# Image patches and text tokens through two attention layers with residuals

A Trainium2 kernel in raw Bass, and a series of changes to it. Each change is traced through the code, then its result is given.

`make_plan` lists the events of all eight images with their dependencies, and `ORDER` holds the resulting sequence for each engine. `build` emits one instruction stream per engine by walking its sequence, after a setup part that loads and folds weights. Patches arrive in the slots of `X`, are transposed on the tensor engine into banks, copied to `XT` by the scalar engine and multiplied with the folded convolution weights `Wf`. The streams are ordered by semaphores alone, among them DMA counts such as `w_loaded`, `fold_loaded` and `x_loaded`, setup counts such as `setup_g`, and the pair `bank_done` and `bank_free` for each bank. The second attention layer splits its queries and keys into bf16 parts, passes them through `scratch` in DRAM and reloads them into `stack`, whose memory serves as `stage` during setup.

## The inputs

The reference program's inputs, by name, type and shape:

~~~text
x: float32 [8, 518, 518, 3]
txt: float32 [8, 77, 128]
L0_tok_conv_w: float32 [16, 16, 15, 128]
L0_tok_conv_b: float32 [128]
L0_tok_gamma: float32 [128]
L0_tok_beta: float32 [128]
L0_tok_dense_w: float32 [128, 128]
L0_tok_dense_b: float32 [128]
L0_attn_W_in: float32 [128, 1536]
L0_attn_b_in: float32 [1536]
L0_attn_W_out: float32 [512, 128]
L0_attn_b_out: float32 [128]
L0_ffn_pos_w: float32 [128, 1, 3]
L0_ffn_pos_b: float32 [128]
L0_ffn_qkv_w: float32 [384, 128]
L0_ffn_qkv_b: float32 [384]
L0_ffn_wo_w: float32 [128, 128]
L0_ffn_wo_b: float32 [128]
~~~

## The kernel

This version passes the check below. Parts that the changes do not touch are left out, as marked.

~~~python
from contextlib import ExitStack
import concourse.bass as bass
from concourse import mybir
B, IMG, CH = 8, 518, 3
P, D = 16, 128
G = (IMG - P) // P + 1
TXT = 77
L = G * G + TXT
NT = (L + 127) // 128
NPT = G * G // 128
LP = NT * 128
LAST = L - (NT - 1) * 128
U = P + 2
UV = U * CH
KU = 2 * UV
NK = U // 2
HA, DK = 8, 64
NP = HA // 2
HF, DF = 8, 16
TOK_EPS, EPS = 1e-3, 1e-5
NEG = -2.0 ** 127
FAR = -2.0 ** 100
MASK = -1.0e9
SHIFTS = [(1, 1), (1, 0), (1, 2), (0, 1), (2, 1)]
Q_PARTS = [0, 0, 1, 1, 0, 2, 1, 2]
K_PARTS = [0, 1, 0, 1, 2, 0, 2, 1]
class Heap:
    def __init__(self, items=()):
        self.items = sorted(items)
    def push(self, item):
        a, lo, hi = self.items, 0, len(self.items)
        while lo < hi:
            mid = (lo + hi) // 2
            if a[mid] < item:
                lo = mid + 1
            else:
                hi = mid
        a.insert(lo, item)
    def pop(self):
        return self.items.pop(0)
    def __bool__(self):
        return bool(self.items)
    def first(self):
        return self.items[0]
HALF = 512
MAIN = 2 * HALF
TAIL = L - MAIN
TILES = HF * NT
BATCH = 4
BATCHES = TILES // BATCH
SLOTS = BATCH + 1
X_SLOTS = 2
STACKS = 3
QUARTER = TILES // 4
PB_SLOTS = 4
PT_SLOTS = 4
BANKS = 3
WG = [list(range(g, min(g + 4, NT))) for g in range(0, NT, 4)]
def pieces(i):
    width = min(128 * (i + 1), L)
    return [(a, min(a + HALF, width)) for a in range(0, width, HALF)]
def groups(i):
    return [[(k, hh) for k in range(i + 1)[2 * g:2 * g + 2] for hh in range(2)] for g in range((i + 2) // 2)]
def last_turn(i, j):
    return min(2 * j + 1, len(groups(i)) - 1)
def x_slot(c, i):
    return 0 if i == 0 else 1 + (c * (NPT - 1) + i - 1) % X_SLOTS
UNIT = [(c, p, i) for c in range(B) for p in range(NP) for i in range(NT)]
FILL = [(*u, j) for u in UNIT for j in range(len(pieces(u[2])))]
WIDE = [f for f in FILL if f[3] < 2]
TURNED = [(*u, g) for u in UNIT for g in range(len(groups(u[2])))]
UNIT_NO, FILL_NO, WIDE_NO, TURNED_NO = ({e: n for n, e in enumerate(x)} for x in (UNIT, FILL, WIDE, TURNED))
OTHER = [(c, i) for c in range(B) for i in range(1, NPT)]
STEP = 6.3
IMAGE = TILES * STEP
class Plan:
    def __init__(self):
        self.events, self.later, self.bank_of, self.use_of = {}, {}, {}, {}
    def add(self, engine, us, due, event, *behind, opens=None, closes=None, lag=0.12, long=False):
        assert event not in self.events, event
        self.events[event] = [engine, us, due, list(behind), opens, closes, lag, long]
    def arrange(self):
# ... lines 83 to 99 left out
        while done < len(events):
# ... lines 101 to 147 left out
            if soon:
                times.append(soon.first()[0])
            while tick and tick.first() <= now + 1e-9:
                tick.pop()
            if tick:
                times.append(tick.first())
            times = [t for t in times if t > now + 1e-9]
            assert times or done == len(events)
# ... lines 156 to 158 left out
def make_plan():
    plan = Plan()
    add = plan.add
    def group(event, us, due, evac, evac_us, *behind, evac_engine="ACT", evac_behind=()):
        add("PE", us, due, event, *behind, *evac_behind, opens=event)
        add(evac_engine, evac_us, due + 1.0, evac, event, *evac_behind, closes=event)
    for c in range(B):
        s0 = c * IMAGE
        c0 = s0 - IMAGE
        t0 = c0 - 30 * STEP
        for i in range(NPT):
            due = t0 + i * 3.0 * STEP
            if i == 0:
                prior = [("turn_x", c - 1, 0, 2)] if c else []
            else:
                n = OTHER.index((c, i)) - X_SLOTS
                prior = [("turn_x", *OTHER[n], 2)] if n >= 0 else []
            add("SP", 0.9, due - 60, ("load_x", c, i), *prior, lag=5.0)
            for j, ks in enumerate(WG):
                group(("turn_x", c, i, j), 0.16 * len(ks), due, ("copy_x", c, i, j), 0.15 + 0.11 * len(ks),
                      ("load_x", c, i), *([("turn_x", c, i, j - 1)] if j else []), evac_behind=[("conv", c, i - 1, j)] if i else [("conv", c - 1, NPT - 1, j)] if c else [])
            for j, ks in enumerate(WG):
                add("PE", 0.31 * len(ks), due + 2, ("conv", c, i, j), ("copy_x", c, i, j),
                    *([("conv", c, i, j - 1)] if j else [("turn_z", c - 1, i // 4)] if c else []), opens=("conv", c, i), closes=(j == 2), long=True)
            add("ACT", 0.27, due + 3, ("copy_y", c, i), ("conv", c, i, 2),
                *([("turn_z", c - 1, i // 4)] if c else []), closes=("conv", c, i))
            add("DVE", 0.45, due + 4, ("stat_t", c, i), ("copy_y", c, i))
        due = t0 + 25 * STEP
        add("DVE", 0.2, due, ("var_t", c), *[("stat_t", c, i) for i in range(NPT)])
        add("ACT", 0.45, due, ("ln_t", c), ("var_t", c))
# ... lines 189 to 191 left out
        for g in range(2):
# ... lines 193 to 196 left out
            add("POOL", 1.25, due + 4, ("bias_h", c, g), ("copy_h", c, g))
        add("SP", 0.1, due, ("load_txt", c), *([("add_res", c - 1, 2)] if c else []), lag=3.0)
        for i in range(NT):
            add("DVE", 0.45, due + 5, ("stat_1", c, i), ("bias_h", c, i // 4) if i < NPT else ("load_txt", c))
# ... lines 201 to 203 left out
        for i in range(NT):
            add("POOL", 0.38, due + 6, ("normal_1", c, i), ("newton_1", c), *[("dense", c, g) for g in range(2)],
                *([("turn_2", c - 1, i // 4)] if c else []))
        for g, ts in enumerate(WG):
            group(("turn_1", c, g), 0.16 * len(ts), due + 7, ("copy_1", c, g), 0.15 + 0.11 * len(ts),
                  *[("normal_1", c, i) for i in ts],
# ... lines 210 to 214 left out
        def fill_due(n):
            return c0 + 1 * STEP + n * pace
        last_fill = [f for f in fills if f[1] == NP - 1][-1]
        for p in range(NP):
# ... lines 219 to 236 left out
            for n in mine:
# ... lines 238 to 262 left out
                if diagonal:
                    J = j
# ... lines 265 to 329 left out
            def tile(back):
                return ((n - back) // TILES, (n - back) % TILES)
# ... lines 332 to 378 left out
PLAN = make_plan()
ORDER = PLAN.arrange()
NTH = {}
# ... lines 382 to 386 left out
def nth(*event):
    return NTH[event]
def image_tile(c, t, back):
    return (c * TILES + t - back) // TILES, (c * TILES + t - back) % TILES
def build(nc, x, txt, conv_w, conv_b, gamma, beta, dense_w, dense_b, W_in, b_in, W_out, b_out,
          pos_w, pos_b, qkv_w, qkv_b, wo_w, wo_b, out):
    f32, bf16 = mybir.dt.float32, mybir.dt.bfloat16
    ALU = mybir.AluOpType
    ACT = mybir.ActivationFunctionType
    AX = mybir.AxisListType
    ctx = ExitStack()
    with ctx:
        def sb(name, shape, dt=f32):
            return ctx.enter_context(nc.sbuf_tensor(name, shape, dt))
        def sem(name):
            return ctx.enter_context(nc.semaphore(name))
# ... lines 403 to 415 left out
        WT = sb("WT", [D, 4, D])
        X = sb("X", [128, 1 + X_SLOTS, U * UV])
        XT = sb("XT", [128, NK * 128])
        Wp = sb("Wp", [D, 2, 3, 2 * DK])
        HN = sb("HN", [128, NPT, D])
        H = sb("H", [128, NT, D])
# ... lines 422 to 424 left out
        PB = sb("PB", [128, PB_SLOTS, 2, HALF])
        PBt = sb("PBt", [128, 2, TAIL])
        PTc = sb("PTc", [128, PT_SLOTS, HALF])
        OT = sb("OT", [128, NP, LP])
# ... lines 429 to 432 left out
        A = sb("A", [128, 3, L])
        E1 = sb("E1", [128, 2, L])
        PT = sb("PT", [128, SLOTS, LP])
        VF_W = NT * HF * (DF + 1)
# ... lines 437 to 449 left out
        gaps = sb("gaps", [128, 2, 2, 2])
        fix = sb("fix", [128, 2, 2, 2])
        rowsum = sb("rowsum", [128, 2, 3, 2])
        sums = sb("sums", [128, 2, 2, 2])
        rinv = sb("rinv", [128, 2, 2])
        top = sb("top", [128, 3, 16])
        negtop = sb("negtop", [128, 3])
        stage = stack[:, :, :, :, :].rearrange("p n a h t -> p (n a h t)").bitcast(f32)
        fold = stage[:, 0:5 * NK * D].rearrange("p (s t d) -> p s t d", s=5, t=NK)
        rawT = stage[:, 0:4 * D].rearrange("p (s d) -> p s d", s=4)
        dW = A[:, 0, 0:D]
        columns = E1[:, :, :].rearrange("p a t -> p (a t)")[:, 0:6 * 128].rearrange("p (s n) -> p s n", s=6)
        Vp = qk[:, 2, :].rearrange("p (t d) -> p t d", t=NT)
        parts = OT[:, :, :].rearrange("p a t -> p (a t)")[:, 0:3 * LP].bitcast(bf16).rearrange(
            "p (a s t) -> p a s t", a=2, s=3)
        qkf = qk[:, 0:2, :]
        zT = X1[:, :, :].rearrange("p t d -> p (t d)")
        Oc = x2T[:, :].rearrange("p (t d) -> p t d", t=NT)
        OcT = xpT
        LN = {"t": 0, "1": 1, "2": 2}
        def Vf_of(rows, k, h):
            o = (k * HF + h) * (DF + 1)
            return Vf[0:rows, o:o + 32]
        def chunk(c, p, i, j):
            if j == 2:
                return PBt[:, :, :]
            a, z = pieces(i)[j]
            return PB[:, WIDE_NO[c, p, i, j] % PB_SLOTS, :, 0:z - a]
        def span(g):
            return slice(HALF * g, min(HALF * g + HALF, LP))
        logit_ps = ctx.enter_context(nc.psum_tensor("logit_ps", [128, 3 * HALF], f32))
        score_ps = ctx.enter_context(nc.psum_tensor("score_ps", [128, 2 * HALF], f32))
        bank_ps = [ctx.enter_context(nc.psum_tensor(f"bank_ps{b}", [128, HALF], f32)) for b in range(BANKS)]
        score_v = score_ps[:, :].rearrange("p (h n) -> p h n", h=2)
        scratch = nc.dram_tensor("qk_parts", (2, 2, 3, D, LP), bf16, kind="Internal").ap()
        w_loaded = sem("w_loaded")
        fold_loaded = sem("fold_loaded")
        zeroed = sem("zeroed")
        cleared = sem("cleared")
        consts = sem("consts")
        setup_v = sem("setup_v")
        setup_g = sem("setup_g")
        setup_pe = sem("setup_pe")
        setup_done = sem("setup_done")
# ... lines 494 to 537 left out
        def bank(group):
            return bank_ps[PLAN.bank_of[group]]
        def claim(group):
            b, use = PLAN.bank_of[group], PLAN.use_of[group]
            if use > 0:
                nc.tensor.wait_ge(bank_free[b], use)
            return bank_ps[b]
        def done(group):
            return bank_done[PLAN.bank_of[group]]
        def free(group):
            return bank_free[PLAN.bank_of[group]]
        def filled(eng, group):
            eng.wait_ge(bank_done[PLAN.bank_of[group]], PLAN.use_of[group] + 1)
            return bank_ps[PLAN.bank_of[group]]
        def copied(eng, *of):
            for b in range(BANKS):
                uses = [PLAN.use_of[group] + 1 for group in of if PLAN.bank_of[group] == b]
                if uses:
                    eng.wait_ge(bank_free[b], max(uses))
        conv_v = conv_w.rearrange("h w c d -> w c h d")
        FIRST_LOADS, ALL_LOADS = 16, 18
        ctx.enter_context(nc.allow_non_contiguous_dma(reason="columns of biases, once"))
        block = ctx.enter_context(nc.Block())
        @block.sync
        def _(sp):
            def load(dst, src):
                sp.dma_start(dst, src).then_inc(w_loaded, 16)
            load(dW, dense_w)
            load(cols[:, 0:1], gamma.rearrange("(p o) -> p o", o=1))
            load(cols[:, 1:2], beta.rearrange("(p o) -> p o", o=1))
            load(cols[:, 2:5], pos_w.rearrange("p o k -> p (o k)"))
            load(cols[:, 5:6], pos_b.rearrange("(p o) -> p o", o=1))
            load(fqkv[:, :], qkv_b.rearrange("(s p) -> p s", p=D))
            for dst, src in ((dbB, dense_b), (boutB, b_out), (woB, wo_b)):
                load(dst[:, :], src.rearrange("(o n) -> o n", o=1).broadcast_to((128, D)))
            for hh in range(2):
                for s in range(3):
                    load(bqkv[DK * hh:DK * hh + DK, :, s],
                         b_in.rearrange("(p h s d) -> h s d p", p=NP, h=2, s=3)[hh, s])
            load(Wo1[:, :, :], W_out.rearrange("(t p) n -> p t n", p=128))
            sp.wait_ge(zeroed, 2)
            for s, (du, dv) in enumerate(SHIFTS):
                for par in range(2):
                    ph0 = (par - du) % 2
                    t0 = (ph0 + du) // 2
                    for c in range(CH):
                        first = par * UV + dv * CH + c
                        sp.dma_start(fold[first:first + CH * (P - 1) + 1:CH, s, t0:t0 + P // 2, :],
                                     conv_v[:, CH * s + c, ph0::2, :]).then_inc(fold_loaded, 16)
            sp.dma_start(Wf[KU:KU + 1, 0, :], conv_b.rearrange("(o n) -> o n", o=1)).then_inc(fold_loaded, 16)
            x_flat = x.rearrange("b h w c -> b (h w c)")
            win_v = W_in.rearrange("c (p h s d) -> p s c h d", p=NP, h=2, s=3)
            def patches(b, row, rows, j0, j1, e0):
                start = x_flat[b].offset + (row * IMG * CH + j0 * P * CH - CH + e0)
                return bass.AP(x.tensor, start, [[P * CH, j1 - j0], [IMG * CH, rows], [1, UV - e0]])
            sp.wait_ge(cleared, 6)
            first_raw = True
            for e in ORDER["SP"]:
                event, c, *of = e
                if event == "load_x":
                    i, = of
                    s = x_slot(c, i)
                    if i == 0 and c > 0:
                        filled(sp, ("turn_x", c - 1, 0, 2))
                    elif i > 0 and OTHER.index((c, i)) >= X_SLOTS:
                        filled(sp, ("turn_x", *OTHER[OTHER.index((c, i)) - X_SLOTS], 2))
                    for r in range(4):
                        row = P * (4 * i + r) - 1
                        u0 = 1 if row < 0 else 0
                        dst = X[32 * r:32 * r + 32, s, :].rearrange("p (u e) -> p u e", u=U)
                        sp.dma_start(dst[1:G, u0:U, :], patches(c, row + u0, U - u0, 1, G, 0)
                                     ).then_inc(x_loaded[s], 16)
                        sp.dma_start(dst[0:1, u0:U, CH:UV], patches(c, row + u0, U - u0, 0, 1, CH)
                                     ).then_inc(x_loaded[s], 16)
                elif event == "load_txt":
                    if c > 0:
                        copied(sp, ("res", c - 1, 2))
                    sp.dma_start(H[0:TXT, NT - 1, :], txt[c]).then_inc(txt_loaded, 16)
                elif event == "load_w":
                    p, = of
                    n = c * NP + p
                    if n >= 2:
                        c2, p2 = divmod(n - 2, NP)
                        for s in range(3):
                            for g in range(3):
                                filled(sp, ("proj", c2, p2, s, g))
                    for s in range(3):
                        sp.dma_start(Wp[:, n % 2, s, :].rearrange("c (h d) -> c h d", h=2), win_v[p, s]
                                     ).then_inc(wp_loaded[n % 2], 16)
                elif event == "save":
                    sp.wait_ge(split_done, nth("split3", c, 0))
                    sp.wait_ge(split_done, nth("split3", c, 1))
                    if c >= 2:
                        n = 4 * (c - 2) + 3
                        sp.wait_ge(stacked[n % STACKS], 256 * (n // STACKS + 1))
                    for a in range(2):
                        sp.dma_start(scratch[c % 2, a].rearrange("s d t -> d s t"), parts[:, a]).then_inc(saved, 16)
                elif event == "stack":
                    quarter, = of
                    n = 4 * c + quarter
                    hs = slice(HF // 4 * quarter, HF // 4 * quarter + HF // 4)
                    sp.wait_ge(saved, 32 * (c + 1))
                    if n >= STACKS:
                        c0, q0 = divmod(n - STACKS, 4)
                        sp.wait_ge(logit_done, nth("logits", c0, QUARTER * (q0 + 1) - 1))
                    else:
                        sp.wait_ge(setup_pe, 2)
                    for a, which in enumerate((Q_PARTS, K_PARTS)):
                        for r, s in enumerate(which):
                            sp.dma_start(stack[DF * r:DF * r + DF, n % STACKS, a, :, :],
                                         scratch[c % 2, a, s].rearrange("(h d) t -> d h t", h=HF)[:, hs, :]
                                         ).then_inc(stacked[n % STACKS], 16)
                elif event == "store":
                    copied(sp, *[("outp", c, g) for g in range(3)])
                    sp.dma_start(out[c, 0:NPT * 128, :].rearrange("(t p) d -> p t d", p=128),
                                 H1[:, c % 2, 0:NPT, :]).then_inc(stored[c % 2], 16)
                    sp.dma_start(out[c, NPT * 128:L, :], H1[0:LAST, c % 2, NT - 1, :]).then_inc(stored[c % 2], 16)
                if first_raw and event == "load_w" and (c, *of) == (0, 0):
                    first_raw = False
                    sp.wait_ge(setup_g, 4)
                    load(rawT[:, 0:3, :], qkv_w.rearrange("(s p) n -> p s n", p=128))
                    load(rawT[:, 3, :], wo_w)
            for half in range(2):
                sp.wait_ge(stored[half], B // 2 * 32)
        @block.gpsimd
        def _(pool):
            nc.gpsimd.memset(stage[:, 0:5 * NK * D], 0.0).then_inc(zeroed, 1)
            nc.gpsimd.memset(Wf[:, 0, :], 0.0).then_inc(zeroed, 1)
            pool.wait_ge(zeroed, 2)
            nc.gpsimd.memset(ident[:, :], 0.0).then_inc(cleared, 1)
            nc.gpsimd.memset(mask_b[:, :], 0.0).then_inc(cleared, 1)
            nc.gpsimd.memset(X[:, :, :], 0.0).then_inc(cleared, 1)
            nc.gpsimd.memset(H[:, NT - 1, :], 0.0).then_inc(cleared, 1)
            nc.gpsimd.memset(xpT[:, :], 0.0).then_inc(cleared, 1)
            nc.gpsimd.memset(Vf[:, :], 1.0).then_inc(cleared, 1)
            nc.gpsimd.memset(XT[:, 0:128], 1.0).then_inc(cleared, 1)
            pool.wait_ge(cleared, 7)
            nc.gpsimd.affine_select(out=ident[:, :], in_=ident[:, :], compare_op=ALU.not_equal, fill=1.0,
                                    base=0, pattern=[[-1, 128]], channel_multiplier=1).then_inc(consts, 1)
            nc.gpsimd.affine_select(out=mask_b[:, :], in_=mask_b[:, :], compare_op=ALU.is_ge, fill=MASK,
                                    base=0, pattern=[[-1, 128]], channel_multiplier=1).then_inc(consts, 1)
            pool.wait_ge(consts, 2)
            nc.gpsimd.tensor_copy(ident_b[:, :], ident[:, :]).then_inc(consts, 1)
            pool.wait_ge(fold_loaded, 16 * 31)
            nc.gpsimd.tensor_tensor(Wf[0:KU], fold[0:KU, 0], fold[0:KU, 1], ALU.add).then_inc(setup_g, 1)
            for s in range(2, 5):
                pool.wait_ge(setup_g, s - 1)
                nc.gpsimd.tensor_tensor(Wf[0:KU], Wf[0:KU], fold[0:KU, s], ALU.add).then_inc(setup_g, 1)
            pool.wait_ge(setup_g, 4)
            pool.wait_ge(setup_done, 4)
            small = [0]
            def settle(ins):
                ins.then_inc(total_g, 1)
                small[0] += 1
                pool.wait_ge(total_g, small[0])
            def rows_of(tile_row):
                return tile_row.unsqueeze(1)
            for e in ORDER["POOL"]:
                event, c, *of = e
                if event in ("normal_t", "normal_1", "normal_2"):
                    i, = of
                    k = LN[event[-1]]
                    pool.wait_ge(rstd_known[k], nth("newton_" + event[-1], c))
                    if event == "normal_1" and i == 0:
                        for g in range(2):
                            filled(pool, ("dense", c, g))
                    src = HN[:, i, :] if k == 0 else H[:, i, :] if k == 1 else H1[:, c % 2, i, :]
                    dst = HN[:, i, :] if k == 0 else X1[:, i, :]
                    nc.gpsimd.tensor_scalar(dst, src, rstd[:, k, i:i + 1], shift[:, k, i:i + 1], ALU.mult, ALU.add
                                            ).then_inc(normal[k], 1)
# ... lines 708 to 713 left out
                elif event == "resid":
                    pool.wait_ge(normal[1], max(nth("normal_1", c, i) for i in range(NT)))
                    nc.gpsimd.tensor_tensor(H[:, :, :], H[:, :, :], X1[:, :, :], ALU.add).then_inc(resid_x, 1)
                elif event == "resid_b":
                    pool.wait_ge(resid_x, c + 1)
                    nc.gpsimd.tensor_tensor(H[:, :, :], H[:, :, :],
                                            boutB[:, :].unsqueeze(1).broadcast_to((128, NT, D)), ALU.add
                                            ).then_inc(resid_done, 1)
                elif event == "gap":
                    p, i = of
                    s, J = UNIT_NO[c, p, i] % 2, len(pieces(i)) - 1
                    pool.wait_ge(rowmax, nth("rowmax", c, p, i, J))
                    nc.gpsimd.tensor_tensor(gaps[:, s, 0:J, :],
                                            negmax[:, s, J, :].unsqueeze(1).broadcast_to((128, J, 2)),
                                            negmax[:, s, 0:J, :], ALU.subtract).then_inc(gap_known, 1)
                elif event == "total":
                    p, i = of
                    s, J = UNIT_NO[c, p, i] % 2, len(pieces(i)) - 1
                    pool.wait_ge(corrected, nth("correct", c, p, i))
                    settle(nc.gpsimd.tensor_tensor(sums[:, s, 0:J, :], fix[:, s, 0:J, :], rowsum[:, s, 0:J, :],
                                                   ALU.mult))
# ... lines 735 to 738 left out
                elif event == "scale":
                    p, i = of
                    s, J = UNIT_NO[c, p, i] % 2, len(pieces(i)) - 1
                    pool.wait_ge(inverted, nth("invert", c, p, i))
                    for j in range(J + 1):
                        w = chunk(c, p, i, j)
# ... lines 745 to 749 left out
                elif event == "wo_add":
                    pool.wait_ge(normal[2], max(nth("normal_2", c, i) for i in range(NT)))
                    rows = H1[:, c % 2, :, :]
                    nc.gpsimd.tensor_tensor(rows, rows, woB[:, :].unsqueeze(1).broadcast_to((128, NT, D)), ALU.add
# ... lines 754 to 759 left out
                elif event == "split2":
                    s, = of
                    pool.wait_ge(split_g, nth("split1", c, s) + nth("split2", c, s) - 1)
                    nc.gpsimd.tensor_copy(parts[:, s, 1, :], qkf[:, s, :]).then_inc(split_g, 1)
                elif event == "split3":
                    s, = of
                    pool.wait_ge(split_g, nth("split1", c, s) + nth("split2", c, s))
                    nc.gpsimd.tensor_tensor(parts[:, s, 2, :], qkf[:, s, :], parts[:, s, 1, :], ALU.subtract
                                            ).then_inc(split_done, 1)
                elif event == "negate":
                    n = c * TILES + of[0]
                    pool.wait_ge(top8, n + 1)
                    nc.gpsimd.tensor_scalar(negtop[:, n % 3:n % 3 + 1], top[:, n % 3, 0:1], -1.0, 0.0,
                                            ALU.mult, ALU.add).then_inc(negated, 1)
                elif event == "mark":
                    n = c * TILES + of[0]
                    pool.wait_ge(cut16, n + 1)
                    nc.gpsimd.tensor_scalar(A[:, n % 3, :], A[:, n % 3, :], FAR / -NEG, FAR, ALU.mult, ALU.add
                                            ).then_inc(marked, 1)
                elif event == "add":
                    n = c * TILES + of[0]
                    pool.wait_ge(logit_free, n + 1)
                    pool.wait_ge(marked, n + 1)
                    nc.gpsimd.tensor_tensor(A[:, n % 3, :], A[:, n % 3, :], E1[:, n % 2, :], ALU.add
                                            ).then_inc(chosen, 1)
                elif event == "mix":
                    pool.wait_ge(rden_known, c + 1)
                    if c + 1 < B:
                        pool.wait_ge(pos_done, c + 2)
                    nc.gpsimd.tensor_tensor(Oc.rearrange("p t (h d) -> p h t d", h=HF),
                                            Os[:, :, 0:DF].rearrange("p (h t) d -> p h t d", h=HF),
# ... lines 791 to 793 left out
        def _(pe):
            def chunks(start, width):
                cuts = [start] + [x for x in range(HALF, 3 * HALF, HALF) if start < x < start + width] + [start + width]
                return list(zip(cuts, cuts[1:]))
            def turn(where, srcs):
                for j, src in enumerate(srcs):
                    w = src.shape[-1]
                    last = nc.tensor.transpose(where[0:w, 128 * j:128 * j + 128], src, ident[:, :])
                return last
            pe.wait_ge(consts, 3)
            pe.wait_ge(setup_v, 3)
            nc.tensor.matmul(score_ps[:, 0:D], columns[:, 0, :], dW, start=True, stop=True)
            for q in range(NP):
                last = nc.tensor.matmul(score_ps[:, HALF:HALF + D], columns[:, 1 + q, :], Wo1[:, q, :],
                                        start=(q == 0), stop=(q == NP - 1))
            last.then_inc(setup_pe, 1)
            pe.wait_ge(w_loaded, 16 * ALL_LOADS)
            for s in range(4):
                last = nc.tensor.transpose(logit_ps[:, D * s:D * s + D], rawT[:, s, :], ident[:, :])
            last.then_inc(setup_pe, 1)
            pe.wait_ge(setup_done, 3)
            nc.tensor.matmul(bank_ps[0][:, 0:D], columns[:, 5, :], WT[:, 3, :], start=True, stop=True
                             ).then_inc(setup_pe, 1)
            pe.wait_ge(setup_done, 4)
            pe.wait_ge(setup_g, 4)
            pe.wait_ge(cleared, 7)
            for e in ORDER["PE"]:
                event, c, *of = e
                if event == "turn_x":
                    i, j = of
                    where = claim(e)
                    s = x_slot(c, i)
                    if j == 0:
                        loads = c + 1 if i == 0 else OTHER.index((c, i)) // X_SLOTS + 1
                        pe.wait_ge(x_loaded[s], 128 * loads)
                    turn(where, [X[:, s, KU * k:KU * k + KU] for k in WG[j]]).then_inc(done(e), 1)
                elif event == "conv":
                    i, j = of
                    group = ("conv", c, i)
                    where = claim(group) if j == 0 else bank(group)
                    copied(pe, ("turn_x", c, i, j))
                    for k in WG[j]:
                        rows = KU + 1 if k == 0 else KU
                        last = nc.tensor.matmul(where[:, 0:D], XT[0:rows, 128 * k:128 * k + 128], Wf[0:rows, k, :],
                                                start=(k == 0), stop=(k == NK - 1))
                    if j == len(WG) - 1:
                        last.then_inc(done(group), 1)
                elif event == "turn_z":
                    g, = of
                    where = claim(e)
                    pe.wait_ge(normal[0], max(nth("normal_t", c, i) for i in WG[g]))
                    turn(where, [HN[:, i, :] for i in WG[g]]).then_inc(done(e), 1)
                elif event == "dense":
                    g, = of
                    where = claim(e)
                    copied(pe, ("turn_z", c, g))
                    for q, i in enumerate(WG[g]):
                        last = nc.tensor.matmul(where[:, 128 * q:128 * q + 128], zT[:, 128 * i:128 * i + 128], gW[:, :],
                                                start=True, stop=True)
                    last.then_inc(done(e), 1)
                elif event in ("turn_1", "turn_2"):
# ... lines 855 to 991 left out
                elif event == "outp":
                    g, = of
                    where = claim(e)
                    copied(pe, ("turn_o", c, g))
                    for q, t in enumerate(WG[g]):
                        last = nc.tensor.matmul(where[:, 128 * q:128 * q + 128], OcT[:, 128 * t:128 * t + 128],
                                                WT[:, 3, :], start=True, stop=True)
                    last.then_inc(done(e), 1)
        @block.scalar
        def _(act):
            nc.scalar.preload_act_table_set("natural_log_exp_and_others")
            for e in ORDER["ACT"]:
                event, c, *of = e
                if event == "copy_x":
                    i, j = of
                    group = ("turn_x", c, i, j)
                    where = filled(act, group)
                    w = 128 * len(WG[j])
                    nc.scalar.copy(XT[0:KU, HALF * j:HALF * j + w], where[0:KU, 0:w]).then_inc(free(group), 1)
                elif event == "copy_y":
                    i, = of
# ... lines 1013 to 1023 left out
                elif event == "copy_z":
                    g, = of
                    group = ("turn_z", c, g)
                    where = filled(act, group)
                    if c > 0 and g == 0:
                        act.wait_ge(resid_x, c)
                    nc.scalar.copy(zT[:, span(g)], where[:, :]).then_inc(free(group), 1)
# ... lines 1031 to 1038 left out
                elif event in ("copy_1", "copy_2"):
# ... lines 1040 to 1043 left out
                    dst = xT if event == "copy_1" else x2T
                    nc.scalar.copy(dst[:, cs], where[:, 0:cs.stop - cs.start]).then_inc(free(group), 1)
                elif event == "keep_p":
                    p, s, g = of
# ... lines 1048 to 1139 left out
                elif event == "keep_o":
                    b, = of
                    group = ("back", c, b)
                    where = filled(act, group)
                    if c > 0 and b == 0:
                        act.wait_ge(mixed, c)
                    nc.scalar.copy(Os[:, BATCH * b:BATCH * b + BATCH, :],
                                   where[:, 0:128].rearrange("p (g e) -> p g e", g=BATCH)[:, :, 0:DF + 1]
                                   ).then_inc(free(group), 1)
                elif event == "copy_o":
                    g, = of
                    group = ("turn_o", c, g)
                    where = filled(act, group)
                    cs = span(g)
                    nc.scalar.copy(OcT[:, cs], where[:, 0:cs.stop - cs.start]).then_inc(free(group), 1)
        @block.vector
        def _(dve):
            dve.wait_ge(w_loaded, 16 * FIRST_LOADS)
            nc.vector.tensor_copy(columns[:, 0, :], cols[:, 1:2].broadcast_to((D, 128))).then_inc(setup_v, 1)
            for q in range(NP):
                last = nc.vector.tensor_copy(columns[:, 1 + q, :], bqkv[:, q, 2:3].broadcast_to((128, 128)))
            last.then_inc(setup_v, 1)
            nc.vector.tensor_copy(columns[:, 5, :], fqkv[:, 2:3].broadcast_to((128, 128))).then_inc(setup_v, 1)
            nc.vector.tensor_scalar(gW[:, :], dW, cols[:, 0:1], None, ALU.mult).then_inc(setup_v, 1)
            nc.vector.tensor_scalar(bqkv[:, :, 0], bqkv[:, :, 0], DK ** -0.5, None, ALU.mult).then_inc(setup_v, 1)
            nc.vector.tensor_scalar(fqkv[:, 0:1], fqkv[:, 0:1], D ** -0.5, None, ALU.mult).then_inc(setup_v, 1)
            nc.vector.tensor_scalar(posw1[:, :], cols[:, 3:4], 1.0, None, ALU.add).then_inc(setup_v, 1)
# ... lines 1167 to 1177 left out
            def settle(ins):
                ins.then_inc(ln_v, 1)
                small["ln"] += 1
                dve.wait_ge(ln_v, small["ln"])
            for e in ORDER["DVE"]:
# ... lines 1183 to 1294 left out
                elif event == "add_out":
# ... lines 1296 to 1300 left out
                    rows = H1[:, c % 2, t0:t1, :].rearrange("p t d -> p (t d)")
                    nc.vector.tensor_tensor(rows, where[:, 0:128 * (t1 - t0)], rows, ALU.add).then_inc(free(group), 1)
_INS = ["x", "txt", "L0_tok_conv_w", "L0_tok_conv_b", "L0_tok_gamma", "L0_tok_beta", "L0_tok_dense_w",
        "L0_tok_dense_b", "L0_attn_W_in", "L0_attn_b_in", "L0_attn_W_out", "L0_attn_b_out", "L0_ffn_pos_w",
        "L0_ffn_pos_b", "L0_ffn_qkv_w", "L0_ffn_qkv_b", "L0_ffn_wo_w", "L0_ffn_wo_b"]
def kernel(**inputs):
# ... lines 1307 to 1311 left out
    for name in _INS:
        a = np.ascontiguousarray(inputs[name])
        arrays[f"in_{name}"] = a
        args.append(nc.dram_tensor(f"in_{name}", a.shape, mybir.dt.from_np(a.dtype), kind="ExternalInput").ap())
    args.append(nc.dram_tensor("out_0", (B, L, D), mybir.dt.float32, kind="ExternalOutput").ap())
# ... lines 1317 to 1320 left out
~~~

## The check

Each version is built for the chip and then run in the instruction-level simulator with its race detector on. The run must end, and the outputs must be finite and agree with the reference within bounds. A version can fail by a data race (a PSUM bank conflict among them), a semaphore race, a deadlock, NaN or inf, wrong values, a read of memory that it has not written, or a refusal by the build. The simulator fills memory that was never written with NaN and refuses most reads of bytes that still belong to an earlier tile.

## Change 1, to the kernel above

~~~diff
--- before.py
+++ after.py
@@ -173,7 +173,7 @@
             else:
                 n = OTHER.index((c, i)) - X_SLOTS
                 prior = [("turn_x", *OTHER[n], 2)] if n >= 0 else []
-            add("SP", 0.9, due - 60, ("load_x", c, i), *prior, lag=5.0)
+            add("SP", 6.0, due - 60, ("load_x", c, i), *prior, lag=4.0)
             for j, ks in enumerate(WG):
                 group(("turn_x", c, i, j), 0.16 * len(ks), due, ("copy_x", c, i, j), 0.15 + 0.11 * len(ks),
                       ("load_x", c, i), *([("turn_x", c, i, j - 1)] if j else []), evac_behind=[("conv", c, i - 1, j)] if i else [("conv", c - 1, NPT - 1, j)] if c else [])
@@ -456,7 +456,7 @@
         negtop = sb("negtop", [128, 3])
         stage = stack[:, :, :, :, :].rearrange("p n a h t -> p (n a h t)").bitcast(f32)
         fold = stage[:, 0:5 * NK * D].rearrange("p (s t d) -> p s t d", s=5, t=NK)
-        rawT = stage[:, 0:4 * D].rearrange("p (s d) -> p s d", s=4)
+        rawT = PB[:, 0, :, :].rearrange("p h n -> p (h n)")[:, 0:4 * D].rearrange("p (s d) -> p s d", s=4)
         dW = A[:, 0, 0:D]
         columns = E1[:, :, :].rearrange("p a t -> p (a t)")[:, 0:6 * 128].rearrange("p (s n) -> p s n", s=6)
         Vp = qk[:, 2, :].rearrange("p (t d) -> p t d", t=NT)
@@ -575,23 +575,14 @@
                     load(bqkv[DK * hh:DK * hh + DK, :, s],
                          b_in.rearrange("(p h s d) -> h s d p", p=NP, h=2, s=3)[hh, s])
             load(Wo1[:, :, :], W_out.rearrange("(t p) n -> p t n", p=128))
-            sp.wait_ge(zeroed, 2)
-            for s, (du, dv) in enumerate(SHIFTS):
-                for par in range(2):
-                    ph0 = (par - du) % 2
-                    t0 = (ph0 + du) // 2
-                    for c in range(CH):
-                        first = par * UV + dv * CH + c
-                        sp.dma_start(fold[first:first + CH * (P - 1) + 1:CH, s, t0:t0 + P // 2, :],
-                                     conv_v[:, CH * s + c, ph0::2, :]).then_inc(fold_loaded, 16)
-            sp.dma_start(Wf[KU:KU + 1, 0, :], conv_b.rearrange("(o n) -> o n", o=1)).then_inc(fold_loaded, 16)
+            load(rawT[:, 0:3, :], qkv_w.rearrange("(s p) n -> p s n", p=128))
+            load(rawT[:, 3, :], wo_w)
             x_flat = x.rearrange("b h w c -> b (h w c)")
             win_v = W_in.rearrange("c (p h s d) -> p s c h d", p=NP, h=2, s=3)
             def patches(b, row, rows, j0, j1, e0):
                 start = x_flat[b].offset + (row * IMG * CH + j0 * P * CH - CH + e0)
                 return bass.AP(x.tensor, start, [[P * CH, j1 - j0], [IMG * CH, rows], [1, UV - e0]])
             sp.wait_ge(cleared, 6)
-            first_raw = True
             for e in ORDER["SP"]:
                 event, c, *of = e
                 if event == "load_x":
@@ -605,7 +596,9 @@
                         row = P * (4 * i + r) - 1
                         u0 = 1 if row < 0 else 0
                         dst = X[32 * r:32 * r + 32, s, :].rearrange("p (u e) -> p u e", u=U)
-                        sp.dma_start(dst[1:G, u0:U, :], patches(c, row + u0, U - u0, 1, G, 0)
+                        sp.dma_start(dst[1:17, u0:U, :], patches(c, row + u0, U - u0, 1, 17, 0)
+                                     ).then_inc(x_loaded[s], 16)
+                        sp.dma_start(dst[17:G, u0:U, :], patches(c, row + u0, U - u0, 17, G, 0)
                                      ).then_inc(x_loaded[s], 16)
                         sp.dma_start(dst[0:1, u0:U, CH:UV], patches(c, row + u0, U - u0, 0, 1, CH)
                                      ).then_inc(x_loaded[s], 16)
@@ -652,11 +645,6 @@
                     sp.dma_start(out[c, 0:NPT * 128, :].rearrange("(t p) d -> p t d", p=128),
                                  H1[:, c % 2, 0:NPT, :]).then_inc(stored[c % 2], 16)
                     sp.dma_start(out[c, NPT * 128:L, :], H1[0:LAST, c % 2, NT - 1, :]).then_inc(stored[c % 2], 16)
-                if first_raw and event == "load_w" and (c, *of) == (0, 0):
-                    first_raw = False
-                    sp.wait_ge(setup_g, 4)
-                    load(rawT[:, 0:3, :], qkv_w.rearrange("(s p) n -> p s n", p=128))
-                    load(rawT[:, 3, :], wo_w)
             for half in range(2):
                 sp.wait_ge(stored[half], B // 2 * 32)
         @block.gpsimd
@@ -815,7 +803,6 @@
             nc.tensor.matmul(bank_ps[0][:, 0:D], columns[:, 5, :], WT[:, 3, :], start=True, stop=True
                              ).then_inc(setup_pe, 1)
             pe.wait_ge(setup_done, 4)
-            pe.wait_ge(setup_g, 4)
             pe.wait_ge(cleared, 7)
             for e in ORDER["PE"]:
                 event, c, *of = e
@@ -825,12 +812,14 @@
                     s = x_slot(c, i)
                     if j == 0:
                         loads = c + 1 if i == 0 else OTHER.index((c, i)) // X_SLOTS + 1
-                        pe.wait_ge(x_loaded[s], 128 * loads)
+                        pe.wait_ge(x_loaded[s], 192 * loads)
                     turn(where, [X[:, s, KU * k:KU * k + KU] for k in WG[j]]).then_inc(done(e), 1)
                 elif event == "conv":
                     i, j = of
                     group = ("conv", c, i)
                     where = claim(group) if j == 0 else bank(group)
+                    if (c, i, j) == (0, 0, 0):
+                        pe.wait_ge(setup_g, 4)
                     copied(pe, ("turn_x", c, i, j))
                     for k in WG[j]:
                         rows = KU + 1 if k == 0 else KU
@@ -999,6 +988,16 @@
                     last.then_inc(done(e), 1)
         @block.scalar
         def _(act):
+            act.wait_ge(zeroed, 2)
+            for s, (du, dv) in enumerate(SHIFTS):
+                for par in range(2):
+                    ph0 = (par - du) % 2
+                    t0 = (ph0 + du) // 2
+                    for c in range(CH):
+                        first = par * UV + dv * CH + c
+                        act.dma_start(fold[first:first + CH * (P - 1) + 1:CH, s, t0:t0 + P // 2, :],
+                                      conv_v[:, CH * s + c, ph0::2, :]).then_inc(fold_loaded, 16)
+            act.dma_start(Wf[KU:KU + 1, 0, :], conv_b.rearrange("(o n) -> o n", o=1)).then_inc(fold_loaded, 16)
             nc.scalar.preload_act_table_set("natural_log_exp_and_others")
             for e in ORDER["ACT"]:
                 event, c, *of = e
@@ -1154,7 +1153,7 @@
                     nc.scalar.copy(OcT[:, cs], where[:, 0:cs.stop - cs.start]).then_inc(free(group), 1)
         @block.vector
         def _(dve):
-            dve.wait_ge(w_loaded, 16 * FIRST_LOADS)
+            dve.wait_ge(w_loaded, 16 * ALL_LOADS)
             nc.vector.tensor_copy(columns[:, 0, :], cols[:, 1:2].broadcast_to((D, 128))).then_inc(setup_v, 1)
             for q in range(NP):
                 last = nc.vector.tensor_copy(columns[:, 1 + q, :], bqkv[:, q, 2:3].broadcast_to((128, 128)))
~~~

The change moves `rawT` from `stage` into `PB` and loads it early, issues the `fold` loads from the scalar queue, splits each patch load, and moves or raises several waits. Two things are to be checked: whether the transposes of `rawT` finish before `PB` slot 0 is first rewritten, and whether every read of `fold` finishes before the first `stack` load overwrites `stage`.

`rawT` takes the first 512 of the 1024 floats of `PB[:, 0]`. Its two loads are the 17th and 18th on `w_loaded`, and the tensor engine transposes it behind `pe.wait_ge(w_loaded, 16 * ALL_LOADS)`, which is 288, the whole total. The four transposes precede the loop over `ORDER["PE"]`, and the Trainium skill's TensorE page states that matmuls complete in program order. Slot 0 first receives chunk `(0, 0, 0, 0)`, whose data descends from image 0's `turn_x` in that loop, so the transposes are finished by then.

`fold` is read only by the four gpsimd adds counted on `setup_g`. gpsimd passes `pool.wait_ge(setup_g, 4)` before its loop, where `split3` raises `split_done`. `save` waits for that, and every `stack` waits for `saved` at 32 or more, so the adds come first.

The other counts agree. The scalar queue issues 30 + 1 `fold_loaded` DMAs behind `zeroed` at 2. Each patch load is 4 × 3 DMAs, 192. The tensor engine first reads `Wf` at conv `(0, 0, 0)`, behind `setup_g` at 4. The vector wait at 288 covers all 18 loads.

Verdict: it passes the check.

Result: the version passed the check.

## Change 2, on top of change 1

~~~diff
--- before.py
+++ after.py
@@ -1153,7 +1153,7 @@
                     nc.scalar.copy(OcT[:, cs], where[:, 0:cs.stop - cs.start]).then_inc(free(group), 1)
         @block.vector
         def _(dve):
-            dve.wait_ge(w_loaded, 16 * ALL_LOADS)
+            dve.wait_ge(w_loaded, 16 * FIRST_LOADS)
             nc.vector.tensor_copy(columns[:, 0, :], cols[:, 1:2].broadcast_to((D, 128))).then_inc(setup_v, 1)
             for q in range(NP):
                 last = nc.vector.tensor_copy(columns[:, 1 + q, :], bqkv[:, q, 2:3].broadcast_to((128, 128)))
~~~

The change lowers the vector engine's opening wait on `w_loaded` from `16 * ALL_LOADS` to `16 * FIRST_LOADS`. Two things are to be checked: whether `w_loaded` at 256 means that the first sixteen loads have landed while the two `rawT` loads share the semaphore, and whether `dW` and `Wo1` are complete when the tensor engine reads them behind `setup_v`.

The sync engine issues eighteen loads on `w_loaded` one after another: sixteen up to `Wo1`, then `rawT[:, 0:3, :]` and `rawT[:, 3, :]`. No wait stands between them, and each adds 16. `16 * FIRST_LOADS` is 256, while the total is 288. The Trainium skill's DMA page states that completion is not FIFO per issuing engine and that an intermediate value does not tell which bytes have landed. Both `rawT` loads and fourteen of the first sixteen also give 16 × 16 = 256. The vector engine's opening wait can therefore pass while two earlier loads, for instance part of `bqkv` and `Wo1`, are still in flight. The semaphore no longer identifies its loads, and this wait is a semaphore race.

The tensor engine's first matmuls read `dW` and `Wo1` behind `pe.wait_ge(consts, 3)` and `pe.wait_ge(setup_v, 3)`. `setup_v` is raised by vector copies that stand behind the ambiguous wait. The tensor engine's own wait for 288 comes only after these matmuls, so nothing else covers `dW` or `Wo1`.

Verdict: it fails with a semaphore race.

Result: the version failed with a semaphore race.

~~~text
SemaphoreRace: DVE (I-52914) waits for semaphore $100 w_loaded >= 256, which can be met by SP (I-52) (incremented it to 16), SP (I-53) (incremented it to 32), SP (I-54) (incremented it to 48), SP (I-55) (incremented it to 64), SP (I-56) (incremented it to 80), SP (I-57) (incremented it to 96), SP (I-58) (incremented it to 112), SP (I-59) (incremented it to 128), SP (I-60) (incremented it to 144), SP (I-61) (incremented it to 160), SP (I-62) (incremented it to 176), SP (I-63) (incremented it to 192), SP (I-64) (incremented it to 208), SP (I-65) (incremented it to 224), SP (I-66) (incremented it to 240), SP (I-67) (incremented it to 256) and also by SP (I-54) (incremented it to 48), SP (I-55) (incremented it to 64), SP (I-56) (incremented it to 80), SP (I-57) (incremented it to 96), SP (I-58) (incremented it to 112), SP (I-59) (incremented it to 128), SP (I-60) (incremented it to 144), SP (I-61) (incremented it to 160), SP (I-62) (incremented it to 176), SP (I-63) (incremented it to 192), SP (I-64) (incremented it to 208), SP (I-65) (incremented it to 224), SP (I-66) (incremented it to 240), SP (I-67) (incremented it to 256), SP (I-68) (incremented it to 272), SP (I-69) (incremented it to 288): on hardware the wait may pass after either.
~~~

## Change 3, on top of change 1

~~~diff
--- before.py
+++ after.py
@@ -555,9 +555,19 @@
                 if uses:
                     eng.wait_ge(bank_free[b], max(uses))
         conv_v = conv_w.rearrange("h w c d -> w c h d")
-        FIRST_LOADS, ALL_LOADS = 16, 18
+        ALL_LOADS = 18
         ctx.enter_context(nc.allow_non_contiguous_dma(reason="columns of biases, once"))
         block = ctx.enter_context(nc.Block())
+        def load_fold(eng, shifts):
+            for s in shifts:
+                du, dv = SHIFTS[s]
+                for par in range(2):
+                    ph0 = (par - du) % 2
+                    t0 = (ph0 + du) // 2
+                    for c in range(CH):
+                        first = par * UV + dv * CH + c
+                        eng.dma_start(fold[first:first + CH * (P - 1) + 1:CH, s, t0:t0 + P // 2, :],
+                                      conv_v[:, CH * s + c, ph0::2, :]).then_inc(fold_loaded, 16)
         @block.sync
         def _(sp):
             def load(dst, src):
@@ -577,6 +587,8 @@
             load(Wo1[:, :, :], W_out.rearrange("(t p) n -> p t n", p=128))
             load(rawT[:, 0:3, :], qkv_w.rearrange("(s p) n -> p s n", p=128))
             load(rawT[:, 3, :], wo_w)
+            sp.wait_ge(zeroed, 2)
+            load_fold(sp, range(3, 5))
             x_flat = x.rearrange("b h w c -> b (h w c)")
             win_v = W_in.rearrange("c (p h s d) -> p s c h d", p=NP, h=2, s=3)
             def patches(b, row, rows, j0, j1, e0):
@@ -989,14 +1001,7 @@
         @block.scalar
         def _(act):
             act.wait_ge(zeroed, 2)
-            for s, (du, dv) in enumerate(SHIFTS):
-                for par in range(2):
-                    ph0 = (par - du) % 2
-                    t0 = (ph0 + du) // 2
-                    for c in range(CH):
-                        first = par * UV + dv * CH + c
-                        act.dma_start(fold[first:first + CH * (P - 1) + 1:CH, s, t0:t0 + P // 2, :],
-                                      conv_v[:, CH * s + c, ph0::2, :]).then_inc(fold_loaded, 16)
+            load_fold(act, range(0, 3))
             act.dma_start(Wf[KU:KU + 1, 0, :], conv_b.rearrange("(o n) -> o n", o=1)).then_inc(fold_loaded, 16)
             nc.scalar.preload_act_table_set("natural_log_exp_and_others")
             for e in ORDER["ACT"]:
~~~

The change puts the `fold` loads into a helper `load_fold`, issues shifts 3 and 4 from the sync queue and the rest from the scalar queue, and removes `FIRST_LOADS`. Two things are to be checked: whether `fold_loaded` reaches `16 * 31` only when the loads of both queues have landed, and whether each queue writes `fold` only after the memset of `stage` is complete.

`load_fold` issues two values of `par` times three of `c`, six DMAs per shift. The scalar queue takes shifts 0 to 2, 18 DMAs, and adds the one of `conv_b`, making 19. The sync queue takes shifts 3 and 4, 12 DMAs. Together these are 31, each adding 16, and nothing printed besides raises `fold_loaded`. The gpsimd wait for `16 * 31` = 496 is the full total, so it passes only when every load of both queues has landed, in whatever order. The queues write different `s` planes of `fold`, so their destinations are disjoint.

`zeroed` receives one increment from the memset of `stage` and one from that of `Wf`. `act.wait_ge(zeroed, 2)` stands before the scalar loads, and `sp.wait_ge(zeroed, 2)` before the sync ones. Two is the sum of both, so each queue issues its `fold` loads after both memsets are complete.

gpsimd issues those memsets without waiting for any engine, so the new sync wait closes no circle. The loads of `w_loaded` still number 18 and stand before it, and the vector wait already names `ALL_LOADS`.

Verdict: it passes the check.

Result: the version passed the check.

## Change 4, to the kernel above

~~~diff
--- before.py
+++ after.py
@@ -670,7 +670,8 @@
             nc.gpsimd.memset(H[:, NT - 1, :], 0.0).then_inc(cleared, 1)
             nc.gpsimd.memset(xpT[:, :], 0.0).then_inc(cleared, 1)
             nc.gpsimd.memset(Vf[:, :], 1.0).then_inc(cleared, 1)
-            nc.gpsimd.memset(XT[:, 0:128], 1.0).then_inc(cleared, 1)
+            pool.wait_ge(cleared, 6)
+            nc.gpsimd.memset(XT[96:128, :], 1.0).then_inc(cleared, 1)
             pool.wait_ge(cleared, 7)
             nc.gpsimd.affine_select(out=ident[:, :], in_=ident[:, :], compare_op=ALU.not_equal, fill=1.0,
                                     base=0, pattern=[[-1, 128]], channel_multiplier=1).then_inc(consts, 1)
~~~

The change replaces the memset of `XT[:, 0:128]` by one of `XT[96:128, :]`, behind an added wait for `cleared` at 6. Two things are to be checked: whether row `KU` of `XT` holds ones at every `conv` matmul that reads `KU + 1` rows, and whether the memset of the rows from 96 up to `KU` is ordered before the first `copy_x` writes them.

`UV` is 18 × 3 = 54, so `KU` is 108. `copy_x` writes `XT[0:KU, ...]`, rows 0 to 107, for the columns of its group. A `conv` matmul reads `KU + 1` rows only for `k == 0`, columns 0 to 127. Row 108 lies within 96 to 127, and the memset puts ones into all its columns. No `copy_x` reaches row 108, so the ones stay for every patch tile of every image. Rows 0 to 95 lose their fill, but each `conv` waits through `copied` for the `copy_x` that writes its columns over all 108 rows.

The memset is the seventh increment of `cleared`. The tensor engine passes `pe.wait_ge(cleared, 7)` before its loop, and `copy_x` waits in `filled` for a `turn_x` of that loop. Rows 96 to 107 are therefore set to ones before the scalar engine overwrites them.

On gpsimd itself, `cleared` at 6 means that the six earlier memsets are complete before this 32-partition one issues. The next gpsimd instruction stands behind `cleared` at 7, so neither neighbour overlaps it.

Verdict: it passes the check.

Result: the version passed the check.

## Change 5, on top of change 3

~~~diff
--- before.py
+++ after.py
@@ -173,7 +173,7 @@
             else:
                 n = OTHER.index((c, i)) - X_SLOTS
                 prior = [("turn_x", *OTHER[n], 2)] if n >= 0 else []
-            add("SP", 6.0, due - 60, ("load_x", c, i), *prior, lag=4.0)
+            add("SP", 0.9, due - 60, ("load_x", c, i), *prior, lag=5.0)
             for j, ks in enumerate(WG):
                 group(("turn_x", c, i, j), 0.16 * len(ks), due, ("copy_x", c, i, j), 0.15 + 0.11 * len(ks),
                       ("load_x", c, i), *([("turn_x", c, i, j - 1)] if j else []), evac_behind=[("conv", c, i - 1, j)] if i else [("conv", c - 1, NPT - 1, j)] if c else [])
~~~

The change sets the planned duration of `load_x` back from 6.0 to 0.9 and its lag from 4.0 to 5.0, so that `PLAN` is arranged anew. Two things are to be checked: whether the new `ORDER` lets every emitted wait be satisfied without a cycle between engines, and whether the waits on `x_loaded` and `turn_x` still guard each slot of `X` in that order.

The figures `0.9` and `lag=5.0` are those of the kernel printed at the top, given as passing, and nothing else in `make_plan` differs from it. `PLAN` therefore yields that kernel's `ORDER`, banks and uses, with the same bank waits. What differs in the streams is setup, the split patch loads and the turns' waits for them. All 18 `w_loaded` loads are issued before the sync engine's first wait. The 12 + 19 `fold_loaded` DMAs wait only for `zeroed`, which gpsimd raises unconditionally. The wait for `setup_g` at conv `(0, 0, 0)` depends on gpsimd adds that need only gpsimd's own earlier setup instructions and those DMAs. No circle arises.

Slot 0 of `X` serves `i == 0`, and slots 1 and 2 alternate over `OTHER`. A reload waits in `filled` for `turn_x` with `j` = 2 of the slot's previous tenant, two places back in `OTHER` or one image back. Matmuls complete in program order, so its turns 0 and 1 are finished too. Each load brings 4 × 3 × 16 = 192, and the turn waits for `192 * loads`. The next reload of that slot cannot yet have been issued, so the count names exactly the loads needed.

Verdict: it passes the check.

Result: the version passed the check.
